# A change to a kernel

A Trainium2 kernel in raw Bass. Each change is traced through the code before it is run; then its result is given, and at the end why.

## The inputs

The reference program's inputs, by name, type and shape:

~~~text
L0_attn_a_x: float32 [2, 1024, 128]
L0_attn_a_Wq: float32 [128, 128]
L0_attn_a_Wk: float32 [128, 128]
L0_attn_a_Wv: float32 [128, 128]
L0_attn_a_Wo: float32 [128, 128]
L0_attn_b_fwd_a_logit: float32 [128]
L0_attn_b_fwd_Wx: float32 [128, 128]
L0_attn_b_fwd_bx: float32 [128]
L0_attn_b_fwd_Wgx: float32 [128, 128]
L0_attn_b_fwd_bgx: float32 [128]
L0_attn_b_fwd_Wga: float32 [128, 128]
L0_attn_b_fwd_bga: float32 [128]
L0_attn_b_fwd_Wo: float32 [128, 128]
L0_attn_b_fwd_bo: float32 [128]
L0_attn_b_bwd_a_logit: float32 [128]
L0_attn_b_bwd_Wx: float32 [128, 128]
L0_attn_b_bwd_bx: float32 [128]
L0_attn_b_bwd_Wgx: float32 [128, 128]
L0_attn_b_bwd_bgx: float32 [128]
L0_attn_b_bwd_Wga: float32 [128, 128]
L0_attn_b_bwd_bga: float32 [128]
L0_attn_b_bwd_Wo: float32 [128, 128]
L0_attn_b_bwd_bo: float32 [128]
L0_attn_b_ld_W: float32 [128, 128]
L0_attn_b_ld_b: float32 [128]
L0_ffn_weight: float32 [128, 128]
L0_ffn_alpha: float32 [1]
L0_ffn_bias: float32 [128]
L1_attn_a_Wq: float32 [128, 128]
L1_attn_a_Wk: float32 [128, 128]
L1_attn_a_Wv: float32 [128, 128]
L1_attn_a_Wo: float32 [128, 128]
L1_attn_a_bo: float32 [128]
L1_attn_b_W_query: float32 [16, 128, 8]
L1_attn_b_W_key: float32 [16, 128, 8]
L1_attn_b_W_val: float32 [16, 128, 8]
L1_attn_b_W_out: float32 [16, 8, 128]
L1_ffn_Wg: float32 [128, 8]
L1_ffn_We: float32 [128, 128]
L1_ffn_be: float32 [128]
~~~

## The kernel

This version passes the check below. Parts that the changes do not touch are left out, as marked.

~~~python
from contextlib import ExitStack
import numpy as np
import concourse.bass as bass
from concourse import mybir
ALU = mybir.AluOpType
ACT = mybir.ActivationFunctionType
AX = mybir.AxisListType
F32 = mybir.dt.float32
BF16 = mybir.dt.bfloat16
F16 = mybir.dt.float16
P = 128
B, S = 2, 1024
N = B * S
NC = N // 512
NT = N // P
H, D = 16, 8
SCALE = float(D) ** -0.5
LN_EPS = 1e-5
DEN_EPS = 1e-8
HALF = 16
QT = P - 1 - 2 * HALF
WT = -(-S // QT)
QW = WT * QT
KW = WT * P
# ... lines 25 to 30 left out
PAIRS = H // 2
KR = 48
ROW_PARTS = ((2, 1, 0, 1, 0, 0), (0, 1, 2, 0, 1, 0))
GROUPS = 4
# ... lines 35 to 38 left out
AHEAD_W = 5
WG = ((0, 4), (4, 4), (8, 3))
OW = 3 * QT
# ... lines 42 to 47 left out
def build(nc, xT, weights, biases, wg, out, stages=8):
    with ExitStack() as ctx:
        def sb(name, shape, dt=F32):
# ... lines 51 to 61 stand in the diff
        wide = ctx.enter_context(nc.psum_tensor("wide", [P, 6, 512], F32))
        def bk(i):
            return wide[:, i, :] if i < 6 else bank[i - 6][:, :]
        x = sb("x", [P, N])
        xcsq = sb("xcsq", [P, 2 * N])
        xc, sq = xcsq[:, 0:N], xcsq[:, N:2 * N]
# ... lines 68 to 90 left out
        aT = sq
        xwin = xcsq[:, 0:B * KW].rearrange("p (b t k) -> p b t k", b=B, t=WT)
        scr = sb("scr", [P, B * KW + 3 * (KW + QW) // 2 + 1])
        kf = scr[:, 0:B * KW]
        partw = scr[:, B * KW:].bitcast(BF16)
        partk = partw[:, 0:3 * KW].rearrange("p (n c) -> p n c", n=3)
        partq = partw[:, 3 * KW:3 * (KW + QW)].rearrange("p (n c) -> p n c", n=3)
        ptw = scr[:, 0:4 * QW].rearrange("p (n c) -> p n c", n=4)
        ow = scr[:, 4 * QW:4 * QW + 4 * OW].rearrange("p (n c) -> p n c", n=4)
        kopw = big[:, 0:PAIRS * B * KW // 2].bitcast(BF16).rearrange("p (n c) -> p n c", n=PAIRS)
        kop = big[:, 0:4 * N].bitcast(BF16).rearrange("p (n c) -> p n c", n=PAIRS)
        ptf = big[:, 4 * N:6 * N].rearrange("p (n c) -> p n c", n=PTS)
        partf = big[:, 4 * N:4 * N + 3072].bitcast(BF16).rearrange("p (n i c) -> p n i c", n=2, i=3)
        of = big[:, 6 * N:6 * N + 512].rearrange("p (n c) -> p n c", n=4)
        denf = big[0:4 * H, 6 * N + 512:6 * N + 1024].rearrange("p (n c) -> p n c", n=4)
        rdenf = big[0:4 * H, 6 * N + 1024:6 * N + 1536].rearrange("p (n c) -> p n c", n=4)
        res = sb("res", [P, 3, 512])
        diag = res[:, 0:2, :].rearrange("p n (t c) -> p n t c", c=P)
        KQs = sb("KQs", [P, PAIRS * B * QW], BF16)
        qopw = KQs[:, :].rearrange("p (n c) -> p n c", n=PAIRS)
        qop = KQs[:, 0:PAIRS * N].rearrange("p (n c) -> p n c", n=PAIRS)
        nmf = sb("nmf", [P, 4, 4])
# ... lines 113 to 118 stand in the diff
        q0f = sb("q0f", [P, B])
        q0m = sb("q0m", [P, B, H])
        o = PAIRS * B * KW // 2
        s0 = big[0:H, o:o + B * WT * P].rearrange("p (b t k) -> p b t k", b=B, t=WT)
        s0s = sb("s0s", [H, B, 4])
        s0t = sb("s0t", [P, B, WT, H])
        o0 = sb("o0", [H, B, H, D + 1])
        o0s = sb("o0s", [H, B, D + 1])
        z0 = sb("z0", [H, B, H, D])
        q0x = sb("q0x", [H, B, 3])
        q0o = sb("q0o", [P, B])
        rg = big[:, 0:3 * N].rearrange("p (n t) -> p n t", n=3)
        rb = big[:, 3 * N:7 * N].rearrange("p (n t) -> p n t", n=2)
        rc = xcsq
        mgb = big[:, 4 * N:5 * N]
# ... lines 134 to 143 left out
        ln_const, win_const, moe_const = sem("ln_const"), sem("win_const"), sem("moe_const")
        q0_const = sem("q0_const")
        tw = sem("tw")
        tw_sum = sem("tw_sum")
        ea_ready = sem("ea_ready")
        x_new = sem("x_new")
# ... lines 150 to 155 left out
        part2, part3, part_v = sem("part2"), sem("part3"), sem("part_v")
        partw_out = [sem(f"partw_out{i}") for i in range(2)]
        q0_max = sem("q0_max")
        opw_in = [sem(f"opw_in{i}") for i in range(16)]
        wx_ready, wx_read = sem("wx_ready"), sem("wx_read")
        ws_ready, ws_exp = sem("ws_ready"), sem("ws_exp")
        wv_done = sem("wv_done")
        w_den, w_in, w_rden = sem("w_den"), sem("w_in"), sem("w_rden")
# ... lines 164 to 170 stand in the diff
        nm_first, nm_split, nm_turned = sem("nm_first"), sem("nm_split"), sem("nm_turned")
        nm_out = [sem(f"nm_out{i}") for i in range(4)]
        nm_in = [sem(f"nm_in{i}") for i in range(8)]
        pv_done, pv_evac = sem("pv_done"), sem("pv_evac")
        o_out = [sem(f"o_out{i}") for i in range(4)]
        o_in = [sem(f"o_in{i}") for i in range(4)]
        o_den, o_eps, o_rden = sem("o_den"), sem("o_eps"), sem("o_rden")
        rb_mm = sem("rb_mm")
        g0 = sem("g0")
        g0v = sem("g0v")
        g0a = sem("g0a")
# ... lines 182 to 198 left out
        QCH = ((0, 5), (5, 5), (10, 1))
# ... lines 200 to 207 left out
        CHUNKS_W = B * (len(QCH) + 2 * len(WG))
        QK_W = B * (len(QCH) + len(WG))
        FULL_CHUNKS = [(i, 2 * b + y) for b in range(B) for i in "kqv" for y in range(2)]
        CBUF = 3
# ... lines 212 to 221 left out
        def place(i):
            blk, h = i // H, i % H
            return blk // 2, blk % 2, h // 2, 64 * (h % 2), h
# ... lines 225 to 235 left out
        def _(sp):
            for c in range(NC):
                sp.dma_start(xch(x, c), xT[:, 512 * c:512 * c + 512]).then_inc(x_loaded, 16)
                sp.wait_ge(x_loaded, 16 * (c + 1))
# ... lines 240 to 245 stand in the diff
            def windowed_attention():
                def store(b, k):
# ... lines 248 to 267 stand in the diff
                    rows = mw_dram[u, 0:2 * WT, 0:QT].rearrange("(a y) q -> a y q", a=2)
                    sp.dma_start(qopw[r + KR:r + KR + 2, p, QW * b:QW * b + QW].rearrange("a (y q) -> a y q", q=QT),
                                 rows).then_inc(nm_in[u % 8], 16)
                def heads_out(u):
                    b, p, r, h = place_w(u)
                    sp.wait_ge(pv_evac, u + 1)
                    sp.dma_start(ow_dram[b, h, :, :].rearrange("r (c q) -> c r q", c=4),
                                 ow[:, u % 4, :]).then_inc(o_out[u % 4], 16)
                def batch_in(b):
                    for j in range(4):
                        sp.wait_ge(o_out[j], 16 * H * (b + 1) // 4)
                    sp.dma_start(denw[:, b, :], ow_dram[b, :, D, 0:S].rearrange("h (g q) -> h g q", g=8)).then_inc(w_den, 16)
                    sp.dma_start(aT[:, S * b:S * b + S], ow_dram[b, :, 0:D, 0:S]).then_inc(w_in, 16)
                for b in range(B):
# ... lines 282 to 294 stand in the diff
                        shift(u - 1)
                    if u == 1:
                        load_group(2)
                load_group(3)
                for u in range(UNITS):
                    if u + AHEAD_W - 1 < UNITS:
                        turned(u + AHEAD_W - 1, mw_dram[u + AHEAD_W - 1, :, :])
                    if u + AHEAD_W - 2 < UNITS:
                        shift(u + AHEAD_W - 2)
# ... lines 304 to 310 left out
                heads_out(UNITS - 1)
                batch_in(1)
# ... lines 313 to 324 stand in the diff
                    b, p0 = g // GROUPS, g % GROUPS * 2
                    for odd in range(2):
                        for k in range(2):
                            load_full(b, k, odd, p0, p0 + 2, 2 * g + odd)
                for b in range(B):
# ... lines 330 to 337 stand in the diff
                for k in range(2):
                    sp.wait_ge(part_out[k], 96 * 2 * layer)
                def shift(i):
                    s = s0 + i
                    b, y, p, r, h = place(i)
                    sp.wait_ge(nm_out[s % 4], 16 * (s // 4 + 1))
                    at = S * b + 512 * y
                    sp.dma_start(qop[r + KR:r + KR + 2, p, at:at + 512],
                                 m_dram[i, 0:8, :].rearrange("(a c) q -> a (c q)", a=2)).then_inc(nm_in[s % 8], 16)
                def heads_out(i):
                    s = s0 + i
# ... lines 349 to 361 stand in the diff
                        shift(i - 1)
                load_group(1)
                for i in range(SLOTS):
# ... lines 365 to 367 left out
                        shift(i + AHEAD - 2)
                    if i in LOADS:
# ... lines 370 to 379 stand in the diff
                    if layer == 0:
                        windowed_attention()
                    else:
                        full_attention(layer)
            for c in range(NC):
                sp.wait_ge(x_new, NC * (nst - 1) + c + 1)
                sp.dma_start(out[:, 512 * c:512 * c + 512], xch(x, c)).then_inc(stored, 16)
            sp.wait_ge(stored, 16 * NC)
        @block.gpsimd
        def _(pool):
            n = [0]
            def step(ins):
                n[0] += 1
                ins.then_inc(c_steps, 1)
                pool.wait_ge(c_steps, n[0])
            def select(v, op, fill, base, pattern, cm):
                step(pool.affine_select(out=v, in_=v, compare_op=op, fill=fill, base=base, pattern=pattern,
                                        channel_multiplier=cm))
            step(pool.memset(meanw[:, :], 1.0 / P))
            step(pool.memset(epsc[:, :], LN_EPS))
            step(pool.memset(ones[:, :], 1.0))
            step(pool.memset(ident[:, :], 0.0))
            select(ident[:, :], ALU.not_equal, 1.0, 0, [[-1, P]], 1)
# ... lines 403 to 408 stand in the diff
            select(hmask[:, :], ALU.is_ge, 0.0, D - 1, [[D, H]], -1)
            step(pool.memset(hmaskT[:, :, :], 1.0))
# ... lines 411 to 418 stand in the diff
            step(pool.memset(maskq[:, :, :], 0.0))
            select(maskq[:, :, 0:P - 1], ALU.is_ge, NEG, 0, [[0, WT], [1, P - 1]], -1)
            select(maskq[:, :, 0:P - 1], ALU.is_ge, NEG, 2 * HALF, [[0, WT], [-1, P - 1]], 1)
            select(maskq[:, :, 0:P - 1], ALU.is_gt, NEG, -HALF, [[QT, WT], [1, P - 1]], 0)
            select(maskq[:, :, 0:P - 1], ALU.is_gt, NEG, S + HALF, [[-QT, WT], [-1, P - 1]], 0)
            step(pool.memset(maskk[:, :, :], 0.0))
            select(maskk[:, :, :], ALU.is_ge, NEG, 0, [[0, WT], [-1, QT]], 1)
            select(maskk[:, :, :], ALU.is_ge, NEG, 2 * HALF, [[0, WT], [1, QT]], -1)
            select(maskk[:, :, :], ALU.is_gt, NEG, -HALF, [[QT, WT], [0, QT]], 1)
            select(maskk[:, :, :], ALU.is_gt, NEG, S + HALF, [[-QT, WT], [0, QT]], -1)
            select(maskk[:, :, :], ALU.is_gt, 0.0, P - 1, [[0, WT], [0, QT]], -1)
            pool.drain().then_inc(win_const, 1)
            step(pool.memset(tri[:, :], 1.0))
            select(tri[:, :], ALU.is_ge, 0.0, 0, [[1, P]], -1)
            step(pool.memset(keep[:, :, :], 1.0))
            step(pool.memset(keep[:, :, 0:1], 0.0))
            for e in range(E):
                step(pool.memset(rank[:, :, e:e + 1], float(E - e)))
            step(pool.memset(sel[:, :, :], 1.0))
            select(sel[:, :, :], ALU.is_ge, 0.0, 0, [[P, 4], [1, P]], -D)
            select(sel[:, :, :], ALU.is_ge, 0.0, D - 1, [[-P, 4], [-1, P]], D)
            step(pool.memset(selw[:, :, :], 0.0))
            select(selw[:, :, :].rearrange("p g (h d) -> p g h d", d=D), ALU.not_equal, 1.0, 0,
                   [[-1, 8], [-8, H], [0, D]], 1)
            pool.drain().then_inc(moe_const, 1)
            def split_shift(s, nm, rows):
                n = nm.shape[1]
                first, second = nms[0:rows, s % 4, 0:n], nms[0:rows, s % 4, n:2 * n]
# ... lines 447 to 451 left out
            if nst > 0:
                for u in range(UNITS):
                    pool.wait_ge(wx_read, len(WG) * (u + 1))
# ... lines 455 to 464 stand in the diff
                        split_shift(UNITS + n, nmf[:, n % 4, :], P)
        @block.tensor
        def _(pe):
            def mm(o, l, r, start=True, stop=True, **kw):
                return nc.tensor.matmul(o, l, r, start=start, stop=stop, **kw)
            def layernorm(k):
                def mean(c):
                    if k == 0:
                        pe.wait_ge(x_loaded, 16 * (c + 1))
                    else:
                        pe.wait_ge(x_new, NC * (k - 1) + c + 1)
                    if c >= 2:
                        pe.wait_ge(ln_cent, NC * k + c - 1)
                    mm(bk(LN_MEAN[c]), meanw[:, :], xch(x, c)).then_inc(ln_mean, 1)
# ... lines 479 to 485 left out
                def spread(c):
# ... lines 487 to 489 left out
                    mm(bk(LN_STD[c]), ones[:, :], res[:, c % 2, :]).then_inc(ln_b, 1)
# ... lines 491 to 495 left out
            def ternary():
                pe.wait_ge(tw, 1)
                mm(bk(6)[:, 0:1], ones[:, :], ts_[:, 0:1]).then_inc(tw_sum, 1)
            def project_window():
# ... lines 500 to 503 left out
                for n, (kind, b, mov, cols, at) in enumerate(chunks()):
                    if n >= CBUF:
                        was, count = free[n - CBUF]
                        if was == "v":
                            pe.wait_ge(part_v, count)
# ... lines 509 to 520 left out
            def project_full(layer):
                done = []
                for n, (kind, c, m) in enumerate(halves(layer)):
# ... lines 524 to 531 left out
                    if kind == "v":
                        for t in range(4 * c, 4 * c + 4):
                            ins = mm(o[:, (t - 4 * c) * P:(t - 4 * c + 1) * P], xnt(t), wn)
                        done.append(("v", NC * (layer - 1) + c + 1))
                    else:
# ... lines 537 to 560 stand in the diff
                        ins = mm(bk(7)[0:H, 160 * b:160 * b + H * (D + 1)], s0t[:, b, t, :],
# ... lines 562 to 570 stand in the diff
                cols = maskk[:, :, :].rearrange("p t k -> p (t k)")[:, 0:512]
# ... lines 572 to 581 stand in the diff
                    if g == 0 and u % H % 4 < 2:
                        pe.wait_ge(opw_in[2 * (4 * (u // H) + u % H // 4) + u % 2], 32)
                    if n >= 3:
                        pe.wait_ge(wx_read, n - 2)
                    mm(bk(g)[0:QT, 0:k * P], identb[0:QT, 0:QT],
                       maskq[0:QT, t:t + k, :].rearrange("p t k -> p (t k)"))
                def maximum(u, g, y):
                    b, p, r, h = place_w(u)
                    t = WG[g][0]
                    q0, k0 = QW * b + QT * y, KW * b + P * y
                    ins = mm(bk(g)[0:QT, (y - t) * P:(y - t + 1) * P], qopw[r:r + KR, p, q0:q0 + QT],
                             kopw[r:r + KR, p, k0:k0 + P], start=False, stop=True, skip_group_check=True)
                    if y == t + WG[g][1] - 1:
                        ins.then_inc(wx_ready, 1)
# ... lines 596 to 601 stand in the diff
                        pe.wait_ge(ws_exp, n - 2)
                    mm(bk(3 + g)[:, 0:k * QT], identb[:, :], maskk[:, t:t + k, :].rearrange("p t k -> p (t k)"))
                def scores(u, g, y):
                    b, p, r, h = place_w(u)
                    t = WG[g][0]
                    q0, k0 = QW * b + QT * y, KW * b + P * y
                    ins = mm(bk(3 + g)[:, (y - t) * QT:(y - t + 1) * QT], kopw[r:r + KR + 2, p, k0:k0 + P],
                             qopw[r:r + KR + 2, p, q0:q0 + QT], start=False, stop=True, skip_group_check=True)
                    if y == t + WG[g][1] - 1:
                        ins.then_inc(ws_ready, 1)
# ... lines 612 to 617 stand in the diff
                        for c in range(4):
                            y = 3 * c + j
                            if y < WT:
# ... lines 621 to 633 stand in the diff
                            mask_maximum(u + AHEAD_W, g)
                        for y in range(t, t + k):
                            scores(u, g, y)
                            if ahead:
                                maximum(u + AHEAD_W, g, y)
# ... lines 639 to 641 left out
            def full_attention(layer):
# ... lines 643 to 646 left out
                def maximum(i, c, half):
                    n = 4 * (n0 + i) + c
                    b, y, p, r, h = place(i)
                    if c == 0 and half == 0:
                        if y == 0 and h % 4 < 2:
                            pe.wait_ge(op_in[2 * (GROUPS * b + h // 4) + h % 2], 32 * layer)
# ... lines 653 to 659 left out
                def scores(i, t):
# ... lines 661 to 667 left out
                    mm(bk(4 + n % 3), kop[r:r + KR + 2, p, k0:k0 + P],
                       qop[r:r + KR + 2, p, q0:q0 + 512]).then_inc(sc_ready, 1)
# ... lines 670 to 699 left out
            def project_out_window():
# ... lines 701 to 710 left out
                pe.wait_ge(g0v, 16)
                for c in range(NC):
                    pe.wait_ge(at_out, c + 1)
                    mm(bk(4 + c), w("wo0"), xch(aT, c)).then_inc(o_mm, 1)
            def project_out(layer):
# ... lines 716 to 724 left out
                def project(c):
                    pe.wait_ge(at_out, NC * layer + c + 1)
                    mm(bk(4 + c), w("wo%d" % layer), xch(aT, c)).then_inc(o_mm, 1)
# ... lines 728 to 732 left out
            def ffn(k):
                pe.wait_ge(tw, 5)
                for c in range(NC):
                    pe.wait_ge(xn_ready, NC * (1 + 2 * k) + c + 1)
                    mm(bk(4 + c), tern[:, :], xn(c)).then_inc(f_mm, 1)
            def recurrent():
                pe.wait_ge(xn_ready, NC * 3)
                n = 0
                for d in range(2):
                    p = "fb"[d]
                    for c in range(NC):
# ... lines 744 to 747 left out
                        mm(bk(c), w(p + "_x"), rg[:, 0, 512 * c:512 * c + 512]).then_inc(r_pe, 1)
                    for c in range(NC):
# ... lines 750 to 753 left out
                        mm(bk(4 + 2 * (n % 2)), w(p + "_gx"), u).then_inc(r_pe, 1)
                        mm(bk(5 + 2 * (n % 2)), w(p + "_ga"), u).then_inc(r_pe, 1)
                        n += 1
                pe.wait_ge(r_dve, R_SCAN)
                for c in range(NC):
                    mm(bk(c), w("f_o"), rg[:, 1, 512 * c:512 * c + 512], stop=False)
                    mm(bk(c), w("b_o"), rg[:, 2, 512 * c:512 * c + 512], start=False).then_inc(r_pe, 1)
                for c in range(NC):
                    pe.wait_ge(r_act, R_GELU2 + c + 1)
                    mm(bk(4 + c), w("ld"), rb[:, 0, 512 * c:512 * c + 512]).then_inc(r_pe, 1)
            def moe(k):
                pe.wait_ge(xn_ready, NC * (6 + 2 * k))
                for t in range(NT):
                    ins = mm(bk(0)[:, t * E:(t + 1) * E], xnt(t), wgs[:, :])
                ins.then_inc(m_pe, 1)
                for c in range(NC):
                    mm(bk(4 + c), w("we"), xn(c)).then_inc(m_pe, 1)
                pe.wait_ge(moe_const, 1)
                pe.wait_ge(m_dve, M_DVE * k + 10)
                mm(bk(1)[:, 0:P], tri[:, :], moh[:, :]).then_inc(m_pe, 1)
                mm(bk(2)[:, 0:P], ones[:, :], moh[:, :]).then_inc(m_pe, 1)
                for c in range(NC):
                    pe.wait_ge(m_dve, M_DVE * k + 17 + c + 1)
                    mm(bk(c), ones[:, :], res[:, c % 2, :]).then_inc(m_pe, 1)
            pe.wait_ge(ln_const, 1)
            for stage in range(nst):
                layernorm(stage)
                if stage == 0:
# ... lines 782 to 788 stand in the diff
                    ffn(stage // 2)
                if stage == 2:
# ... lines 791 to 798 left out
        def _(act):
# ... lines 800 to 812 left out
            def project_window():
                act.wait_ge(xn_ready, NC)
                for b in range(B):
                    act.copy(xwin[:, b, :, P - 1:P],
                             xp[:, b, HALF:HALF + 1].unsqueeze(1).broadcast_to((P, WT, 1))).then_inc(win_ready, 1)
# ... lines 818 to 822 left out
                for n, (kind, b, _, cols, at) in enumerate(chunks()):
                    src = bk(n % CBUF)[:, 0:cols]
                    act.wait_ge(proj_mm, n + 1)
                    if kind == "v":
                        fn(V[:, at:at + cols // P, :, 0:D], src.rearrange("p (t h d) -> p t h d", h=H, d=D),
                           ACT.Copy).then_inc(part_v, 1)
                    else:
# ... lines 830 to 838 left out
                        fn(o[:, 0, :], src, ACT.Copy).then_inc(part1, 1)
# ... lines 840 to 845 left out
            def project_full(layer):
# ... lines 847 to 851 left out
                for n, (kind, c, m) in enumerate(halves(layer), 3 * NC * (layer - 1)):
                    act.wait_ge(fp_mm, n + 1)
                    src = bk(4 + n % CBUF)
                    if kind == "v":
                        fn(V[:, 4 * c:4 * c + 4, :, 0:D], src.rearrange("p (t h d) -> p t h d", h=H, d=D),
                           ACT.Copy).then_inc(fp_v, 1)
                    else:
# ... lines 859 to 861 left out
                        fn(partf[:, k, 0, 512 * (c % 2):512 * (c % 2) + 512], src, ACT.Copy).then_inc(fp_first, 1)
                    if before:
                        second(*before)
                    before = (k, c, m) if kind != "v" else None
# ... lines 866 to 877 stand in the diff
                        ins = fn(dst, src, ACT.Exp, bias=s0s[:, b, 1:2], scale=SCALE)
                    ins.then_inc(g0a, 1)
            def windowed_attention():
                for k in range(2):
                    act.wait_ge(partw_out[k], 96 * B)
                def weights(u, g):
# ... lines 884 to 888 left out
                    fn(ptw[:, u % 4, QT * t:QT * (t + k)], bk(3 + g)[:, 0:k * QT], ACT.Exp,
                       scale=SCALE).then_inc(ws_exp, 1)
# ... lines 891 to 901 left out
            def full_attention(layer):
                s0 = UNITS + (layer - 1) * SLOTS
                n0 = (layer - 1) * SLOTS
                def weights(i, t):
# ... lines 906 to 909 left out
                    fn(ptf[:, n % PTS, :], bk(4 + n % 3), ACT.Exp, scale=SCALE).then_inc(sc_exp, 1)
# ... lines 911 to 922 left out
            def recurrent():
# ... lines 924 to 940 left out
                for d in range(2):
                    for c in range(NC):
                        at = 512 * (NC * d + c)
# ... lines 944 to 975 left out
        def _(dve):
# ... lines 977 to 981 left out
            def layernorm(k):
# ... lines 983 to 993 left out
                def normalise(c):
                    dve.wait_ge(ln_b, NC * k + c + 1)
                    tt(xn(c), xch(xc, c), bk(LN_STD[c]), ALU.mult).then_inc(xn_ready, 1)
# ... lines 997 to 999 left out
            def ternary():
                nc.vector.tensor_reduce(ts_[:, 0:1], w("tern"), AX.X, ALU.add,
                                        apply_absolute_value=True).then_inc(tw, 1)
                dve.wait_ge(tw_sum, 1)
                nc.vector.tensor_scalar(ts_[:, 1:2], bk(6)[:, 0:1], 1.0 / (P * P), 0.7,
                                        ALU.mult, ALU.mult).then_inc(tw, 1)
                dve.wait_ge(tw, 2)
                nc.vector.tensor_scalar(ts_[:, 2:3], ts_[:, 1:2], -1.0, None, ALU.mult).then_inc(tw, 1)
                dve.wait_ge(tw, 3)
                nc.vector.tensor_scalar(tg[:, 0, :], w("tern"), ts_[:, 1:2], bcol("alpha"), ALU.is_gt, ALU.mult)
                nc.vector.tensor_scalar(tg[:, 1, :], w("tern"), ts_[:, 2:3], bcol("alpha"), ALU.is_lt,
                                        ALU.mult).then_inc(tw, 1)
                dve.wait_ge(tw, 4)
                tt(tern[:, :], tg[:, 0, :], tg[:, 1, :], ALU.subtract).then_inc(tw, 1)
            def project_window():
# ... lines 1015 to 1019 left out
                def third(m, r, o):
                    dve.wait_ge(part2, m + 1)
                    tt(o[:, 2, :], r, o[:, 1, :], ALU.subtract).then_inc(part3, 1)
                before = None
                m = 0
                for n, (kind, b, _, cols, at) in enumerate(chunks()):
                    if kind != "v":
                        o, r = (partk if kind == "k" else partq)[:, :, at:at + cols], res[:, m % CBUF, 0:cols]
                        dve.wait_ge(part1, m + 1)
                        if m >= CBUF:
                            dve.wait_ge(part3, m - CBUF + 1)
                        tt(r, bk(n % CBUF)[:, 0:cols], o[:, 0, :], ALU.subtract).then_inc(residue, 1)
# ... lines 1032 to 1037 left out
            def project_full(layer):
# ... lines 1039 to 1043 left out
                for n, (kind, c, m) in enumerate(halves(layer), 3 * NC * (layer - 1)):
# ... lines 1045 to 1048 left out
                            dve.wait_ge(fp_third, m - 2)
                        tt(res[:, m % 3, :], bk(4 + n % CBUF), partf[:, k, 0, 512 * (c % 2):512 * (c % 2) + 512],
                           ALU.subtract).then_inc(fp_res, 1)
# ... lines 1052 to 1077 stand in the diff
                    tt(o0[:, b, :, :], bk(7)[0:H, 160 * b:160 * b + H * (D + 1)].rearrange("p (h d) -> p h d", h=H),
                       hmaskT[:, :, :], ALU.mult).then_inc(g0v, 1)
                    dve.wait_ge(g0v, k + 1)
                    nc.vector.tensor_reduce(o0s[:, b, :], o0[:, b, :, :].rearrange("p h d -> p d h"), AX.X,
                                            ALU.add).then_inc(g0v, 1)
                    dve.wait_ge(g0v, k + 2)
                    nc.vector.reciprocal(s0s[:, b, 2:3], o0s[:, b, D:D + 1]).then_inc(g0v, 1)
                    dve.wait_ge(g0v, k + 3)
                    nc.vector.tensor_scalar(o0s[:, b, 0:D], o0s[:, b, 0:D], s0s[:, b, 2:3], None,
                                            ALU.mult).then_inc(g0v, 1)
                    dve.wait_ge(g0v, k + 4)
# ... lines 1089 to 1096 stand in the diff
                    dve.wait_ge(nm_out[s % 4], 16 * (s // 4))
                nc.vector.transpose(nmt[:, s % 4, :], nms[:, s % 4, :]).then_inc(nm_turned, 1)
            def windowed_attention():
                def maximum(u, g):
                    t, k = WG[g]
                    dve.wait_ge(wx_ready, len(WG) * u + g + 1)
                    nc.vector.tensor_reduce(nmw[0:QT, u % 4, t:t + k],
                                            bk(g)[0:QT, 0:k * P].rearrange("p (t k) -> p t k", k=P),
                                            AX.X, ALU.max, negate=True).then_inc(wx_read, 1)
                def reciprocal(b):
                    dve.wait_ge(w_den, 16 * (b + 1))
                    nc.vector.reciprocal(denw[:, b, :], denw[:, b, :]).then_inc(w_rden, 1)
                for u in range(UNITS):
                    for g in range(len(WG)):
# ... lines 1111 to 1116 stand in the diff
                reciprocal(1)
            def full_attention(layer):
                s0 = UNITS + (layer - 1) * SLOTS
                def maximum(i, c):
# ... lines 1121 to 1123 left out
                    nc.vector.tensor_reduce(nmf[:, (s0 + i) % 4, c:c + 1],
                                            wide[:, k:k + 2, :].rearrange("p g c -> p (g c)"), AX.X, ALU.max,
                                            negate=True).then_inc(mx_read, 1)
                for i in range(SLOTS):
                    for c in range(4):
# ... lines 1129 to 1135 stand in the diff
            def reciprocal(layer, blk):
                dve.wait_ge(o_den, 16 * (NC * (layer - 1) + blk + 1))
                d = denf[:, blk, :]
                if layer == 1:
                    nc.vector.tensor_scalar(d, d, DEN_EPS, None, ALU.add).then_inc(o_eps, 1)
                    dve.wait_ge(o_eps, blk + 1)
                nc.vector.reciprocal(rdenf[:, blk, :], d).then_inc(o_rden, 1)
            def add_projection(layer, stage):
                for c in range(NC):
                    if layer == 0:
                        dve.wait_ge(w_in, 16 * (c // 2 + 1))
                    else:
                        dve.wait_ge(o_in[c], 64 * layer)
                    dve.wait_ge(rb_mm, NC * layer + c + 1)
                    tt(xch(aT, c), xch(aT, c), bk(c), ALU.mult).then_inc(at_out, 1)
                    if layer == 0 and c == 2:
                        dve.wait_ge(at_out, 3)
                        nc.vector.tensor_copy(aT.rearrange("p (b s) -> p b s", b=B)[:, :, 0:1],
                                              q0o[:, :].unsqueeze(2)).then_inc(g0v, 1)
                for c in range(NC):
                    dve.wait_ge(o_mm, NC * layer + c + 1)
                    if layer == 1:
                        nc.vector.scalar_tensor_tensor(xch(x, c), bk(4 + c), bcol("bo"), xch(x, c), ALU.add,
                                                       ALU.add).then_inc(x_new, 1)
                    else:
                        tt(xch(x, c), bk(4 + c), xch(x, c), ALU.add).then_inc(x_new, 1)
            def ffn(k):
                for c in range(NC):
                    dve.wait_ge(f_mm, NC * k + c + 1)
                    nc.vector.scalar_tensor_tensor(xch(x, c), bk(4 + c), bcol("ffn_b"), xch(x, c), ALU.add,
                                                   ALU.add).then_inc(x_new, 1)
            def recurrent():
# ... lines 1168 to 1172 left out
                for d in range(2):
                    for c in range(NC):
                        at = 512 * (NC * d + c)
# ... lines 1176 to 1180 left out
                for d in range(2):
                    for c in range(NC):
                        at = 512 * (NC * d + c)
# ... lines 1184 to 1187 left out
                for d in range(2):
                    for b in range(B):
                        at = N * d + S * b
# ... lines 1191 to 1204 left out
                for c in range(NC):
# ... lines 1206 to 1209 left out
                    tt(xch(x, c), y, xch(x, c), ALU.add).then_inc(x_new, 1)
            def moe(k):
# ... lines 1212 to 1243 left out
                m(tt(mgate[:, :], mst[:, 5, :], mst[:, 3, :], ALU.mult))
# ... lines 1245 to 1249 left out
                for c in range(NC):
                    dve.wait_ge(m_act, M_ACT * k + 2 + c)
                    y = xch(xc, c)
                    nc.vector.scalar_tensor_tensor(y, bk(4 + c), bcol("be"), xch(mgb, c), ALU.add,
                                                   ALU.mult).then_inc(m_y, 1)
                    dve.wait_ge(m_y, NC * k + c + 1)
                    tt(xch(x, c), y, xch(x, c), ALU.add).then_inc(x_new, 1)
            dve.wait_ge(ln_const, 1)
            for stage in range(nst):
                layernorm(stage)
                if stage == 0:
# ... lines 1261 to 1267 stand in the diff
                    ffn(stage // 2)
                if stage == 2:
                    recurrent()
# ... lines 1271 to 1277 left out
def kernel(**inputs):
# ... lines 1279 to 1281 left out
    def rows(name):
# ... lines 1283 to 1292 left out
    bs.update(ld_b=a["L0_attn_b_ld_b"], ffn_b=a["L0_ffn_bias"], bo=a["L1_attn_a_bo"], be=a["L1_ffn_be"],
              alpha=np.repeat(a["L0_ffn_alpha"], P))
# ... lines 1295 to 1306 left out
~~~

## The check

Each version is built for the chip and then run in the instruction-level simulator with its race detector on. The run must end, and the outputs must be finite and agree with the reference within bounds. A version can fail by a data race, a semaphore race, a deadlock, NaN or inf, wrong values, a read of memory that it has not written, or a refusal by the build. The simulator fills memory that was never written with NaN and refuses most reads of bytes that still belong to an earlier tile.

## Change 1, to the kernel above

~~~diff
--- before.py
+++ after.py
@@ -51,11 +51,12 @@
             return ctx.enter_context(nc.sbuf_tensor(name, shape, dt))
         def sem(name):
             return ctx.enter_context(nc.semaphore(name))
-        qw_dram = nc.dram_tensor("qw_dram", (6, D, H, B * QW), BF16).ap()
-        kw_dram = nc.dram_tensor("kw_dram", (6, D, H, B * KW), BF16).ap()
+        qw_dram = nc.dram_tensor("qw_dram", (KR, H, B * QW), BF16).ap()
+        kw_dram = nc.dram_tensor("kw_dram", (KR + 2, H, B * KW), BF16).ap()
         mw_dram = nc.dram_tensor("mw_dram", (UNITS, 32, P), BF16).ap()
         ow_dram = nc.dram_tensor("ow_dram", (B, H, 32, 4 * OW), F32).ap()
-        kq_dram = nc.dram_tensor("kq_dram", (2, 6, D, H, N), BF16).ap()
+        qf_dram = nc.dram_tensor("qf_dram", (KR, H, N), BF16).ap()
+        kf_dram = nc.dram_tensor("kf_dram", (KR + 2, H, N), BF16).ap()
         m_dram = nc.dram_tensor("m_dram", (SLOTS, 32, P), BF16).ap()
         o_dram = nc.dram_tensor("o_dram", (4, H, 4, 32, P), F32).ap()
         bank = [ctx.enter_context(nc.psum_tensor(f"bank{i}", [P, 512], F32)) for i in range(2)]
@@ -113,6 +114,7 @@
         nms = sb("nms", [P, 4, 32], BF16)
         nmt = sb("nmt", [P, 4, 32], BF16)
         nmw = sb("nmw", [P, 4, WT])
+        onesb = sb("onesb", [P, 2 * H * B * KW // P], BF16)
         sel = sb("sel", [4 * H, 4, P])
         selw = sb("selw", [P, 8, P])
         denw = sb("denw", [P, B, P])
@@ -164,7 +166,7 @@
         fp_mm, fp_first, fp_res = sem("fp_mm"), sem("fp_first"), sem("fp_res")
         fp_second, fp_third, fp_v = sem("fp_second"), sem("fp_third"), sem("fp_v")
         part_out = [sem(f"part_out{i}") for i in range(2)]
-        ones_rows = sem("ones_rows")
+        ones_rows, ones_out = sem("ones_rows"), sem("ones_out")
         op_in = [sem(f"op_in{i}") for i in range(4 * GROUPS)]
         sc_ready, sc_exp = sem("sc_ready"), sem("sc_exp")
         mx_ready, mx_read = sem("mx_ready"), sem("mx_read")
@@ -240,6 +242,11 @@
             sp.dma_start(W[:, :, :], weights).then_inc(w_loaded, 16)
             sp.dma_start(bias[:, :], biases).then_inc(w_loaded, 16)
             sp.dma_start(wgs[:, :], wg).then_inc(w_loaded, 16)
+            sp.wait_ge(ones_rows, 1)
+            for dram in (kw_dram, kf_dram):
+                cols = dram.shape[2] * H * 2 // P
+                sp.dma_start(dram[KR:KR + 2, :, :].rearrange("r h c -> (r h c)").rearrange("(p c) -> p c", c=cols),
+                             onesb[:, 0:cols]).then_inc(ones_out, 16)
             def turned(s, dst):
                 sp.wait_ge(nm_turned, s + 1)
                 sp.dma_start(dst.rearrange("j (g q) -> g j q", g=4), nmt[:, s % 4, :]).then_inc(nm_out[s % 4], 16)
@@ -248,20 +255,18 @@
                     sp.wait_ge(part3, 2 * len(WG) * b + len(WG) * (2 - k))
                     for j, i in enumerate(ROW_PARTS[k]):
                         if k:
-                            dst, src = qw_dram[j, :, :, QW * b:QW * b + QW], partq[:, i, :]
+                            dst, src = qw_dram[j * D:j * D + D, :, QW * b:QW * b + QW], partq[:, i, :]
                         else:
-                            dst, src = kw_dram[j, :, :, KW * b:KW * b + KW], partk[:, i, :]
+                            dst, src = kw_dram[j * D:j * D + D, :, KW * b:KW * b + KW], partk[:, i, :]
                         sp.dma_start(dst.rearrange("d h c -> h d c"), src).then_inc(partw_out[k], 16)
                 def load_group(g):
                     b, p0 = g // 4, g % 4 * 2
                     for odd in range(2):
                         r, h = 64 * odd, slice(2 * p0 + odd, 2 * p0 + 4, 2)
-                        sp.dma_start(kopw[r:r + KR, p0:p0 + 2, KW * b:KW * b + KW],
-                                     kw_dram[:, :, h, KW * b:KW * b + KW].rearrange("a d h t -> (a d) h t")
-                                     ).then_inc(opw_in[2 * g + odd], 16)
+                        sp.dma_start(kopw[r:r + KR + 2, p0:p0 + 2, KW * b:KW * b + KW],
+                                     kw_dram[:, h, KW * b:KW * b + KW]).then_inc(opw_in[2 * g + odd], 16)
                         sp.dma_start(qopw[r:r + KR, p0:p0 + 2, QW * b:QW * b + QW],
-                                     qw_dram[:, :, h, QW * b:QW * b + QW].rearrange("a d h t -> (a d) h t")
-                                     ).then_inc(opw_in[2 * g + odd], 16)
+                                     qw_dram[:, h, QW * b:QW * b + QW]).then_inc(opw_in[2 * g + odd], 16)
                 def shift(u):
                     b, p, r, h = place_w(u)
                     sp.wait_ge(nm_out[u % 4], 16 * (u // 4 + 1))
@@ -282,13 +287,14 @@
                     for k in (1, 0):
                         store(b, k)
                     if b == 0:
-                        sp.wait_ge(win_const, 1)
+                        sp.wait_ge(ones_out, 32)
                         for k in range(2):
                             sp.wait_ge(partw_out[k], 96)
                         load_group(0)
                         load_group(1)
                 for k in range(2):
                     sp.wait_ge(partw_out[k], 96 * B)
+                sp.wait_ge(win_const, 1)
                 for u in range(AHEAD_W - 1):
                     turned(u, mw_dram[u, :, :])
                     if u:
@@ -313,12 +319,13 @@
             def store_full(layer, b, k):
                 sp.wait_ge(fp_third, 8 * (layer - 1) + 4 * b + 2 * k + 2)
                 for j, i in enumerate(ROW_PARTS[k]):
-                    dst = kq_dram[k, j, :, :, S * b:S * b + S].rearrange("d h c -> h d c")
+                    dst = (qf_dram if k else kf_dram)[j * D:j * D + D, :, S * b:S * b + S].rearrange("d h c -> h d c")
                     sp.dma_start(dst, partf[:, k, i, :]).then_inc(part_out[k], 16)
             def load_full(b, k, odd, p0, p1, group):
-                dst, r = qop if k else kop, 64 * odd
-                src = kq_dram[k, :, :, 2 * p0 + odd:2 * p1:2, S * b:S * b + S].rearrange("a d h t -> (a d) h t")
-                sp.dma_start(dst[r:r + KR, p0:p1, S * b:S * b + S], src).then_inc(op_in[group], 16)
+                dst, src, rows = (qop, qf_dram, KR) if k else (kop, kf_dram, KR + 2)
+                r = 64 * odd
+                sp.dma_start(dst[r:r + rows, p0:p1, S * b:S * b + S],
+                             src[:, 2 * p0 + odd:2 * p1:2, S * b:S * b + S]).then_inc(op_in[group], 16)
             def full_attention(layer):
                 s0 = UNITS + (layer - 1) * SLOTS
                 def load_group(g):
@@ -330,8 +337,6 @@
                     for k in range(2):
                         store_full(layer, b, k)
                     if b == 0:
-                        if layer == 1:
-                            sp.wait_ge(ones_rows, 2)
                         for k in range(2):
                             sp.wait_ge(part_out[k], 96 * (2 * layer - 1))
                         load_group(0)
@@ -349,13 +354,13 @@
                     sp.wait_ge(pv_evac, s + 1)
                     sp.dma_start(o_dram[i // H, i % H, :, :, :].rearrange("c r q -> (c r) q"),
                                  of[:, s % 4, :]).then_inc(o_out[s % 4], 16)
-                def block_in(blk):
+                def sums_in(blk):
                     for j in range(4):
                         sp.wait_ge(o_out[j], 16 * (s0 + H * (blk + 1)) // 4)
                     sp.dma_start(denf[:, blk, :], o_dram[blk, :, :, D, :].rearrange("h c q -> c h q")).then_inc(o_den, 16)
-                    for c in range(4):
-                        at = 512 * blk + P * c
-                        sp.dma_start(aT[:, at:at + P], o_dram[blk, :, c, 0:D, :]).then_inc(o_in[blk], 16)
+                def block_in(blk, c):
+                    at = 512 * blk + P * c
+                    sp.dma_start(aT[:, at:at + P], o_dram[blk, :, c, 0:D, :]).then_inc(o_in[blk], 16)
                 for i in range(AHEAD - 1):
                     turned(s0 + i, m_dram[i, :, :])
                     if i:
@@ -370,10 +375,15 @@
                         load_group(LOADS[i])
                     if i:
                         heads_out(i - 1)
-                        if i % H == 0:
-                            block_in(i // H - 1)
+                    if i >= H:
+                        if i % H == 2:
+                            sums_in(i // H - 1)
+                        elif 3 <= i % H < 7:
+                            block_in(i // H - 1, i % H - 3)
                 heads_out(SLOTS - 1)
-                block_in(3)
+                sums_in(3)
+                for c in range(4):
+                    block_in(3, c)
             for stage in range(nst):
                 if stage in (0, 4, 6):
                     layer = {0: 0, 4: 1, 6: 2}[stage]
@@ -403,6 +413,7 @@
             step(pool.memset(xp[:, :, 0:HALF], 0.0))
             step(pool.memset(xp[:, :, HALF + S:PADW], 0.0))
             pool.drain().then_inc(ln_const, 1)
+            pool.memset(onesb[:, :], 1.0).then_inc(ones_rows, 1)
             step(pool.memset(V[:, :, :, D:D + 1], 1.0))
             step(pool.memset(hmask[:, :], 1.0))
             select(hmask[:, :], ALU.is_ge, 0.0, 0, [[-D, H]], 1)
@@ -411,8 +422,6 @@
             select(hmaskT[:, :, :], ALU.is_equal, 0.0, 0, [[-1, H], [0, D + 1]], 1)
             step(pool.memset(s0[:, :, :, :], 0.0))
             pool.drain().then_inc(q0_const, 1)
-            for r in (32, 96):
-                step(pool.memset(kopw[r:r + 32, :, :], 1.0))
             step(pool.memset(nms[:, :, :], 0.0))
             step(pool.memset(identb[:, :], 0.0))
             select(identb[:, :], ALU.not_equal, 1.0, 0, [[-1, P]], 1)
@@ -455,10 +464,6 @@
                     split_shift(u, nmw[0:QT, u % 4, :], QT)
             for layer in (1, 2):
                 if nst > 2 * layer + 2:
-                    if layer == 1:
-                        pool.wait_ge(x_new, NC * 3)
-                        for r in (32, 96):
-                            pool.memset(kop[r:r + 32, :, :], 1.0).then_inc(ones_rows, 1)
                     for i in range(SLOTS):
                         n = (layer - 1) * SLOTS + i
                         pool.wait_ge(mx_read, 4 * (n + 1))
@@ -537,24 +542,23 @@
                         ins = mm(o, wn, xn(c))
                         done.append((kind, m + 1))
                     ins.then_inc(fp_mm, 1)
-            def query_zero():
-                pe.wait_ge(q0_const, 1)
-                pe.wait_ge(g0v, 1)
-                pe.wait_ge(part3, QK_W)
-                pe.wait_ge(part_v, CHUNKS_W - QK_W)
-                for b in range(B):
-                    for t in range(0, WT, 5):
-                        k = min(5, WT - t)
-                        cols = kf[:, b * KW + t * P:b * KW + (t + k) * P].rearrange("p (t k) -> p t k", k=P)
-                        ins = mm(bk(3 * b + t // 5)[0:H, 0:k * QT].rearrange("p (t k) -> p t k", k=QT),
-                                 q0m[:, b, :], cols[:, :, HALF:HALF + QT])
-                    ins.then_inc(g0, 1)
+            def zero_scores(b):
+                if b:
+                    pe.wait_ge(g0a, 1)
+                for t in range(0, WT, 5):
+                    k = min(5, WT - t)
+                    cols = kf[:, b * KW + t * P:b * KW + (t + k) * P].rearrange("p (t k) -> p t k", k=P)
+                    ins = mm(bk(3 + t // 5)[0:H, 0:k * QT].rearrange("p (t k) -> p t k", k=QT),
+                             q0m[:, b, :], cols[:, :, HALF:HALF + QT])
+                ins.then_inc(g0, 1)
+            def zero_turn():
                 pe.wait_ge(g0a, 2)
                 for b in range(B):
                     for t in range(WT):
                         ins = nc.tensor.transpose(bk(6)[:, (b * WT + t) * H:(b * WT + t + 1) * H],
                                                   s0[:, b, t, :], ident[0:H, 0:H])
                 ins.then_inc(g0, 1)
+            def zero_values():
                 pe.wait_ge(g0v, 4)
                 for b in range(B):
                     for t in range(WT):
@@ -562,9 +566,10 @@
                                  V[:, b * WT + t, :, :].rearrange("p h d -> p (h d)"),
                                  start=(t == 0), stop=(t == WT - 1))
                 ins.then_inc(g0, 1)
+            def zero_column():
                 pe.wait_ge(g0v, 14)
                 for b in range(B):
-                    ins = mm(bk(6)[:, 400 + b:401 + b], z0[:, b, :, :].rearrange("p h d -> p (h d)"),
+                    ins = mm(bk(7)[:, 400 + b:401 + b], z0[:, b, :, :].rearrange("p h d -> p (h d)"),
                              ones[0:H, 0:1])
                 ins.then_inc(g0, 1)
             def keep_busy(count, o):
@@ -572,10 +577,11 @@
                 for _ in range(count):
                     mm(o, identb[:, :], cols)
             def windowed_attention():
-                pe.wait_ge(g0v, 15)
+                pe.wait_ge(part3, QK_W)
+                pe.wait_ge(part_v, CHUNKS_W - QK_W)
                 pe.wait_ge(win_const, 1)
                 keep_busy(2, bk(6))
-                keep_busy(2, bk(7))
+                keep_busy(20, bk(7))
                 def mask_maximum(u, g):
                     n = len(WG) * u + g
                     t, k = WG[g]
@@ -596,6 +602,8 @@
                 def mask_scores(u, g):
                     n = len(WG) * u + g
                     t, k = WG[g]
+                    if u == 0:
+                        pe.wait_ge(g0a, 2)
                     if g == 0:
                         pe.wait_ge(nm_in[u % 8], 16 * (u // 8 + 1))
                     if n >= 3:
@@ -612,6 +620,10 @@
                 def values(u):
                     b, p, r, h = place_w(u)
                     pe.wait_ge(ws_exp, len(WG) * (u + 1))
+                    if u == 0:
+                        pe.wait_ge(g0v, 4)
+                    if u == 1:
+                        pe.wait_ge(g0v, 15)
                     if u >= 2:
                         pe.wait_ge(pv_evac, u - 1)
                     for j in range(3):
@@ -621,13 +633,25 @@
                                 ins = mm(bk(6 + u % 2)[32 * c:32 * c + D + 1, QT * j:QT * j + QT],
                                          V[:, b * WT + y, h, :], ptw[:, u % 4, QT * y:QT * y + QT])
                     ins.then_inc(wv_done, 1)
+                pe.wait_ge(q0_const, 1)
+                pe.wait_ge(g0v, 1)
                 for u in range(AHEAD_W):
                     for g, (t, k) in enumerate(WG):
                         mask_maximum(u, g)
                         for y in range(t, t + k):
                             maximum(u, g, y)
+                        keep_busy(1, bk(7))
+                    if u == 0:
+                        zero_scores(0)
+                    if u == 2:
+                        zero_scores(1)
+                    if u == 3:
+                        zero_turn()
+                zero_values()
                 for u in range(UNITS):
                     ahead = u + AHEAD_W < UNITS
+                    if u == 1:
+                        zero_column()
                     for g, (t, k) in enumerate(WG):
                         mask_scores(u, g)
                         if ahead:
@@ -782,7 +806,6 @@
                     pe.wait_ge(w_loaded, 48)
                     project_window()
                     ternary()
-                    query_zero()
                     windowed_attention()
                     project_out_window()
                 if stage in (1, 3):
@@ -866,12 +889,12 @@
                 for k in range(2):
                     act.wait_ge(part_out[k], 96 * 2 * layer)
             def query_zero():
-                act.wait_ge(g0v, 3)
                 for b in range(B):
+                    act.wait_ge(g0v, 2 + b)
                     for t in range(0, WT, 5):
                         k = min(5, WT - t)
                         n = min(k * QT, S - t * QT)
-                        src = bk(3 * b + t // 5)[0:H, 0:n]
+                        src = bk(3 + t // 5)[0:H, 0:n]
                         dst = s0[:, b, t:t + k, HALF:HALF + QT] if n == k * QT else s0[:, b, t, HALF:HALF + n]
                         if n == k * QT:
                             src = src.rearrange("p (t k) -> p t k", k=QT)
@@ -1052,26 +1075,28 @@
                     if before:
                         third(*before)
                     before = (k, c, m) if kind != "v" else None
-            def query_zero():
+            def zero_heads():
                 dve.wait_ge(part1, QK_W)
                 dve.wait_ge(q0_const, 1)
                 for b in range(B):
                     ins = nc.vector.tensor_scalar(q0m[:, b, :], hmask[:, :], q0f[:, b:b + 1], None, ALU.mult)
                 ins.then_inc(g0v, 1)
-                for b in range(B):
-                    dve.wait_ge(g0, b + 1)
-                    for t in range(0, WT, 5):
-                        c = min(5 * QT, S - t * QT)
-                        ins = nc.vector.tensor_reduce(q0x[:, b, t // 5:t // 5 + 1],
-                                                      bk(3 * b + t // 5)[0:H, 0:c], AX.X, ALU.max)
-                    ins.then_inc(q0_max, 1)
-                    dve.wait_ge(q0_max, 1 + 2 * b)
-                    nc.vector.tensor_reduce(s0s[:, b, 0:1], q0x[:, b, :], AX.X, ALU.max).then_inc(q0_max, 1)
-                    dve.wait_ge(q0_max, 2 + 2 * b)
-                    nc.vector.tensor_scalar(s0s[:, b, 1:2], s0s[:, b, 0:1], -SCALE, None, ALU.mult).then_inc(g0v, 1)
+            def zero_maximum(b):
+                dve.wait_ge(g0, b + 1)
+                for t in range(0, WT, 5):
+                    c = min(5 * QT, S - t * QT)
+                    ins = nc.vector.tensor_reduce(q0x[:, b, t // 5:t // 5 + 1],
+                                                  bk(3 + t // 5)[0:H, 0:c], AX.X, ALU.max)
+                ins.then_inc(q0_max, 1)
+                dve.wait_ge(q0_max, 1 + 2 * b)
+                nc.vector.tensor_reduce(s0s[:, b, 0:1], q0x[:, b, :], AX.X, ALU.max).then_inc(q0_max, 1)
+                dve.wait_ge(q0_max, 2 + 2 * b)
+                nc.vector.tensor_scalar(s0s[:, b, 1:2], s0s[:, b, 0:1], -SCALE, None, ALU.mult).then_inc(g0v, 1)
+            def zero_turned():
                 dve.wait_ge(g0, 3)
                 nc.vector.tensor_copy(s0t[:, :, :, :].rearrange("p b t h -> p (b t h)"),
                                       bk(6)[:, 0:B * WT * H]).then_inc(g0v, 1)
+            def zero_divide():
                 dve.wait_ge(g0, 4)
                 k = 4
                 for b in range(B):
@@ -1089,8 +1114,9 @@
                     tt(z0[:, b, :, :], hmaskT[:, :, 0:D], o0s[:, b, 0:D].unsqueeze(1).broadcast_to((H, H, D)),
                        ALU.mult).then_inc(g0v, 1)
                     k += 5
+            def zero_out():
                 dve.wait_ge(g0, 5)
-                nc.vector.tensor_copy(q0o[:, :], bk(6)[:, 400:400 + B]).then_inc(g0v, 1)
+                nc.vector.tensor_copy(q0o[:, :], bk(7)[:, 400:400 + B]).then_inc(g0v, 1)
             def turn(s):
                 dve.wait_ge(nm_split, s + 1)
                 if s >= 4:
@@ -1111,6 +1137,16 @@
                         maximum(u, g)
                         if g == 0 and u:
                             turn(u - 1)
+                        if u == AHEAD_W + 1 and g == 0:
+                            zero_out()
+                    if u == 0:
+                        zero_maximum(0)
+                    if u == 2:
+                        zero_maximum(1)
+                    if u == 3:
+                        zero_turned()
+                    if u == AHEAD_W:
+                        zero_divide()
                     if u == H + 10:
                         reciprocal(0)
                 turn(UNITS - 1)
@@ -1129,7 +1165,7 @@
                         maximum(i, c)
                         if c == 0 and i:
                             turn(s0 + i - 1)
-                    if i % H == 4 and i > H:
+                    if i % H == 6 and i > H:
                         reciprocal(layer, i // H - 1)
                 turn(s0 + SLOTS - 1)
                 reciprocal(layer, 3)
@@ -1261,7 +1297,7 @@
                     dve.wait_ge(w_loaded, 48)
                     project_window()
                     ternary()
-                    query_zero()
+                    zero_heads()
                     windowed_attention()
                     add_projection(0, 0)
                 if stage in (1, 3):
~~~

### Trace

1. Hunks in order.
 - DRAM: `qw_dram` (48 rows), `kw_dram` (50), and `qf_dram`/`kf_dram` replace `kq_dram`.
 - New SBUF `onesb`, new semaphore `ones_out`; SP writes the ones rows to DRAM.
 - Window stores and loads reindexed; `kopw` loads take 50 rows; the SP `win_const` wait moves later.
 - Full stores and loads likewise; the `ones_rows` 2 wait goes.
 - `block_in` splits into `sums_in` and per-column `block_in`, spread over i % H = 2..6.
 - Pool: one memset of `onesb`; memsets of `kopw` and `kop` removed.
 - PE: `query_zero` split into `zero_scores`, `zero_turn`, `zero_values`, `zero_column` inside `windowed_attention`; banks 3 to 5 serve both batches, the column moves to bank 7; `keep_busy` grows.
 - ACT: `g0v` waits 2 + b. DVE: `query_zero` split; `reciprocal` moves to i % H == 6.

2. Ones rows. S = 1024, QT = 95, WT = 11, QW = 1045, KW = 1408. `onesb` has 2·16·2·1408/128 = 704 columns of BF16. For `kw_dram`, cols = 2816·16·2/128 = 704; for `kf_dram`, 2048·16·2/128 = 512. Two whole rows are contiguous, so the view fills exactly. `pool.memset(onesb[:, :], 1.0).then_inc(ones_rows, 1)` precedes the SP wait for 1, and Pool needs nothing from SP to get there. `sp.wait_ge(ones_out, 32)` is the full sum of both DMAs, which is what the Trainium skill's DMA page requires of a completion count, so sharing that semaphore is sound.

3. Loads. `kopw[r:r + KR + 2, ...]` covers partitions 0..49 and 64..113; the source is 50 × 2 × 1408, the same shape. `scores` reads r..r+50, `maximum` r..r+48, so no unwritten row is read. `opw_in` still gets two DMAs, 32. Does PE read rows 48 and 49 of `kopw` before they land? The `opw_in` wait for 32 in `mask_maximum` covers them.

4. The removed `ones_rows` 2 wait. Could layer 1's load into `kop` overtake stage 2's use of `rg` in `big`? `store_full` waits for `fp_third`, which follows layer 1's projection, and that follows stage 4's layernorm, whose mean waits `x_new` at NC·(k − 1) + c + 1, that is 13 and up. Pool formerly waited for 12. The order remains.

5. `sums_in`. At i = 18 `heads_out(16)` and `heads_out(17)` are already issued, so could their increments on `o_out[0]` and `o_out[1]` meet the wait meant for slots 12 and 13? `heads_out(16)` first waits `pv_evac` for that slot, and the evacuation rewrites `of[:, s % 4, :]`, which must await slot 12's store. That evacuation wait is in left-out lines; nothing printed shows a fault. Blocks 0..2 are handled up to i = 54 < 64, block 3 at the end: four column DMAs each, `o_in[blk]` 64 per layer. DVE's `reciprocal` moves from i % H == 4 to 6, as the sums move from 0 to 2, so the same lead is kept and no new cycle shows.

6. Zero-query scores. PE: `zero_scores(0)` writes banks 3, 4, 5 at u = 0. DVE `zero_maximum(0)` waits `g0` 1, reads them and sets `g0v` to 2; ACT waits 2 and brings `g0a` to 1; `zero_scores(1)` waits `g0a` 1. With b = 1: `g0` 2, `g0v` 3, `g0a` 2. `mask_scores` at u == 0 waits `g0a` 2 before writing bank 3. `kf` aliases `ptw`, but ACT writes `ptw` only after those scores, so that closes too.

7. Banks 6 and 7 later. `zero_turn` writes bank 6, `zero_turned` reads it and sets `g0v` 4; `values(0)` waits 4. `zero_values` writes bank 7 columns up to 304; DVE's `zero_divide` runs `g0v` to 14; `zero_column` waits 14, writes bank 7 columns 400 and 401; `zero_out` sets 15; `values(1)` waits 15. Cycle? `zero_divide` sits after DVE's unit-5 maxima, which PE issues at u = 0; `zero_out` after `maximum(6, 0)`, which PE issues in u = 1 after `zero_column`. No cycle.

8. The start of PE's `windowed_attention`. It was `pe.wait_ge(g0v, 15)`; it is now
 `pe.wait_ge(part3, QK_W)`, `pe.wait_ge(part_v, CHUNKS_W - QK_W)`, `pe.wait_ge(win_const, 1)`, then `keep_busy(2, bk(6))`. Who last used bank 6? PE's `ternary` wrote `bk(6)[:, 0:1]` with `tw_sum`, and DVE reads it: `dve.wait_ge(tw_sum, 1)` then `nc.vector.tensor_scalar(ts_[:, 1:2], bk(6)[:, 0:1], ...)`, with `tw` going to 2. Which of the new waits comes after that read?
 - `part3` is incremented by DVE in `project_window`, which DVE runs before `ternary`. QK_W is reached with the read still ahead.
 - `part_v` comes from ACT's copies of V chunks, with no tie to `tw`.
 - `win_const` is Pool's drain after its masks; Pool waits on nothing from DVE there.
 PE itself waits only for `tw` 1 before the sum. The next `tw` wait is 5, in `ffn`, much later.

9. Does `keep_busy` wait by itself? Its body is `cols = maskk...` and a loop of `mm(o, identb[:, :], cols)`: no wait. The wait that would order the read, `pe.wait_ge(g0v, 1)` (DVE's `zero_heads` runs after `ternary`), now stands after both `keep_busy` calls, just before the `for u` loop. In the old code `query_zero` had it ahead of everything, and `g0v` 15 followed.

10. Walk: PE issues the sum matmul; it completes and sets `tw_sum` to 1. DVE starts its read of column 0 of bank 6. PE passes `part3` and, once ACT and Pool are through, the other two, and issues a 512-column matmul over bank 6, all 128 partitions, column 0 included. Nothing orders DVE's read before that write. The Trainium skill's PSUM page says TensorE writing and VectorE reading one bank and quadrant at once is a collision, unarbitrated; if the write came first, the sum in `ts_` would be wrong as well. `keep_busy(20, bk(7))` has no such reader: bank 7 has no printed reader before `zero_divide`.

11. Weighing. The unordered pair on bank 6 is present on every schedule, since it follows from missing order, though a late Pool could separate the two in time. The remaining places close or depend on left-out lines. The forecast is that the race detector reports PE's `keep_busy` write on bank 6 against DVE's `ternary` read, before wrong values could be seen.

Verdict before the run: it fails with a data race (chance of passing: 8 in 100).

### Result

The version failed with a data race.

~~~text
PsumBankConflict: PSUM bank conflict (core 0): PE WRITE(bank0) and the earlier DVE READ(bank0) both use PSUM bank 0, partitions 0-31, and nothing orders them: the earlier instruction is DVE instruction #64 and engine PE is only synchronized with DVE instructions through #63.
Prior Instruction I-18044 : DVE TensorScalarPtr wait:S[tw_sum]>=1 out=[dt.float32@ts__set+1:[[4, 128], [1, 1]]] in=[dt.float32@bank0_set:[[512, 128], [1, 1]], 0.00006103515625, 0.7] op0=AluOpType.mult reverse0=False op1=AluOpType.mult reverse1=False apply_transpose=False is_tensor_scalar_addr=False is_scalar_tensor_tensor=False is_tensor_tensor_scan=False negate_second_output=False  update:S[tw]++1
Current Instruction I-2330 :  PE Matmult wait:S[win_const]>=1 out=[dt.float32@bank0_set:[[512, 128], [1, 512]]] in=[dt.bfloat16@maskk_set:[[1045, 128], [1, 512]], dt.bfloat16@identb_set:[[128, 128], [1, 128]]] start_tensor_calc=True stop_tensor_calc=True tile_size=(128, 128) tile_position=(0, 0) 
~~~

## Trying a fix

Steps 8 to 10 found it: `bank0` is `bk(6)`, DVE #64 is the `tw_sum` read in `ternary`, and PE is synchronized only through #63. PE needs an ordering wait before `keep_busy(2, bk(6))`; moving the existing `g0v` wait supplies it.

~~~diff
--- before.py
+++ after.py
@@ -580,4 +580,5 @@
                 pe.wait_ge(part3, QK_W)
                 pe.wait_ge(part_v, CHUNKS_W - QK_W)
+                pe.wait_ge(g0v, 1)
                 pe.wait_ge(win_const, 1)
                 keep_busy(2, bk(6))
@@ -635,5 +636,4 @@
                     ins.then_inc(wv_done, 1)
                 pe.wait_ge(q0_const, 1)
-                pe.wait_ge(g0v, 1)
                 for u in range(AHEAD_W):
                     for g, (t, k) in enumerate(WG):
~~~

DVE raises `g0v` to 1 in `zero_heads`, after the `tw` waits that follow the bank read, so both `keep_busy` calls now come after it. `zero_heads` needs only `part1` and `q0_const`, neither of which depends on the moved PE point, so no deadlock should arise. No count changes. The remaining risk is a second fault hidden behind this one, in the split bank 3 to 7 handoffs or the later DMA order. Chance of passing: 84 in 100.

The patched version passed the check.

The pass confirms that `keep_busy(2, bk(6))` is now ordered after the read; the patched version was not run on a chip. The patch cures the fault with more order than needed: `tw` 2 already follows the read, while `g0v` 1 also waits for the rest of `ternary` and `zero_heads`. It gives up only the overlap of both `keep_busy` calls with that work. The loop after them waited for `g0v` 1 already.

## Why change 1 failed

The rule is that a matmul may write a PSUM bank and quadrant only once it is ordered behind every earlier access of another engine to them, here DVE's read, by a direct wait or through other engines. Before the change, `query_zero` waited for `g0v` 1, and `pe.wait_ge(g0v, 15)` stood ahead of `keep_busy`. By the Trainium skill's PSUM page, such a meeting raises an error and can return wrong data. A run on a chip could go wrong so if the timing meets; none was made.

The trace in hindsight. The forecast was right. Steps 8 to 10 decided it and hold: they list the three waits that now stand ahead of `keep_busy` (`win_const` stood there before the change too), show that none follows the `bk(6)` read, and find `pe.wait_ge(g0v, 1)` below both `keep_busy` calls.

The recounted figures hold: 704 and 512 columns of ones, bank 7 columns up to 304, `g0v` 4, 14 and 15, `x_new` 13 against 12.

Step 5 rested on the left-out evacuation wait for `of`. Later increments on `o_out` are safe where they are ordered after the counted ones, which that wait likely ensures. The patched version keeps all the other rearrangements and passed as a whole, so the simulator reported no fault in those of steps 2 to 7; no run tested any of them alone.

To carry over. When a removed or moved block carried a wait, look at each matmul that now runs earlier and find the last access of each other engine to its PSUM bank and quadrant, including one in an unrelated helper such as `ternary`; then name the wait, direct or through other engines, that orders the matmul after it.
